# A change to a kernel

A Trainium2 kernel in raw Bass. Each change is traced through the code before it is run; then its result is given, and at the end why.

## The inputs

The reference program's inputs, by name, type and shape:

~~~text
L0_attn_hidden_states: float32 [4, 512, 512]
L0_attn_Wq: float32 [512, 2048]
L0_attn_Wk: float32 [512, 2048]
L0_attn_Wv: float32 [512, 2048]
L0_attn_Wo: float32 [2048, 512]
L0_attn_bo: float32 [512]
L0_ffn_gate_w: float32 [8, 512]
L0_ffn_gate_proj_w: float32 [8, 256, 512]
L0_ffn_up_proj_w: float32 [8, 256, 512]
L0_ffn_down_proj_w: float32 [8, 512, 256]
L0_c: float32 [4, 512]
L0_wmod: float32 [512, 3072]
L1_attn_W_in: float32 [1024, 512]
L1_attn_W_out: float32 [512, 1024]
L1_attn_A_theta: float32 [2, 512, 16]
L1_attn_B_real: float32 [2, 512, 16]
L1_attn_B_imag: float32 [2, 512, 16]
L1_attn_C_real: float32 [2, 512, 16]
L1_attn_C_imag: float32 [2, 512, 16]
L1_attn_norm_w: float32 [512]
L1_ffn_w_gate: float32 [512, 2048]
L1_ffn_w_up: float32 [512, 2048]
L1_ffn_w_down: float32 [2048, 512]
L1_c: float32 [4, 512]
L1_wmod: float32 [512, 3072]
~~~

## The kernel

This version passes the check below. Parts that the changes do not touch are left out, as marked.

~~~python
from contextlib import ExitStack
import concourse.bass as bass
from concourse import mybir
F32 = mybir.dt.float32
F32R = mybir.dt.float32r
BF16 = mybir.dt.bfloat16
I32 = mybir.dt.int32
U32 = mybir.dt.uint32
ALU = mybir.AluOpType
ACT = mybir.ActivationFunctionType
AX_X = mybir.AxisListType.X
P = 128
NB = 4
S = 512
H = 512
NT = S // P
NC = H // P
GA = 8
GE = 8
GD = 4
HD = 64
VW = 2 * HD + 2
# ... lines 23 to 26 left out
HI, LO = 0, 1
# ... lines 28 to 31 left out
NSA, NSB, NSD = 4, 4, 6
BASE_B = NSA * GA
# ... lines 34 to 51 left out
def tail_of(stage, g, b):
    if b > 0:
        return (stage, g, b - 1) if stage != "C" else None
    if isinstance(g, int) and g == 0:
        return {"A": None, "B": ("A", GA - 1, 3), "C": ("B", GE - 1, 3), "D": None}[stage]
    return stage, g - 1, 3
def plan_ring():
    at, n = {("ln", 0, 0): 0, ("ln", 0, 1): NT}, 2 * NT
    for stage, groups in (("A", GA), ("B", GE), ("C", 1), ("D", GD)):
# ... lines 61 to 76 left out
RING = plan_ring()
# ... lines 78 to 105 left out
def build(nc, x_in, wa, wbe, wdn, winout, coef, cT, wmod0, wmod1, gwT, bo, norm_w, out, rows_d):
    with ExitStack() as ctx:
        def sb(name, shape, dt=F32):
            return ctx.enter_context(nc.sbuf_tensor(name, shape, dt))
        def sem(name):
            return ctx.enter_context(nc.semaphore(name))
        x = sb("x", [P, NB * NT, H])
        hT = sb("hT", [P, 2, NC, NB * S], F32R)
        stage = sb("stage", [P, 2, 1024])
        tmp = sb("tmp", [P, 2, S])
        row = sb("row", [P, 2, H])
        xn = sb("xn", [P, NT, H])
        ident = sb("ident", [P, P])
        modc = sb("modc", [P, 4, 2, NC, NB])
        scT = sb("scT", [P, 2, NC, NB])
        cTs = sb("cTs", [P, 2, NC, NB])
        kcoef = sb("kcoef", [P, 8])
# ... lines 123 to 146 left out
        (W1a, mstage) = shared([lambda a: a("W1a", [P, 4096], F32R), lambda a: a("mstage", [P, 4, 1024])])
        hold1 = sb("hold1", [P, 4096])
        W1b = sb("W1b", [P, 4096], F32R)
        (W2, (prow, ptmp)) = shared([lambda a: a("W2", [P, 4096], F32R),
                                     lambda a: (a("prow", [NB, 6, H]), a("ptmp", [NB, 2, H]))])
# ... lines 152 to 171 left out
        M = W1b[:, :].rearrange("p (s c n) -> p s c n", s=2, c=NC)
# ... lines 173 to 175 left out
        bank = [ctx.enter_context(nc.psum_tensor(f"bank{i}", [P, 512], F32)) for i in range(8)]
        TAIL = bank[2:4]
        YB = [0, 1, 4, 5, 6, 7]
# ... lines 179 to 187 left out
        col_done = sem("mod_columns_done")
# ... lines 189 to 198 left out
        split_hi = sem("split_hi")
        split_done = sem("split_done")
        row_full = [sem(f"row_full{i}") for i in range(2)]
        crow_full = [sem(f"crow_full{i}") for i in range(3)]
        ring_full = sem("ring_full")
        ring_read = sem("ring_read")
        ring_done = sem("ring_done")
        ln_chain = sem("ln_chain")
# ... lines 207 to 213 stand in the diff
        kvmm = sem("a_kv_accumulated")
        kvb_hi = sem("a_kvb_hi")
        kvb_lo = sem("a_kvb_lo")
        nn_full = sem("a_norm_num_full")
        r_max = sem("a_norm_clipped")
        r_rec = sem("a_norm_inverted")
        o_num = sem("a_out_normalised")
        o_hi = sem("a_out_hi")
        o_lo = sem("a_out_lo")
        bo_add = sem("a_bias_added")
        bg_full = sem("b_gate_full")
        bu_full = sem("b_up_full")
# ... lines 226 to 230 left out
        m_loaded = [sem(f"m_loaded{i}") for i in range(4)]
        m_scaled = sem("m_scaled")
# ... lines 233 to 243 left out
        du_full = sem("d_up_full")
# ... lines 245 to 254 left out
        def _(sp):
# ... lines 256 to 264 left out
            def raw(n, j, src, size):
                if not (isinstance(n, int) and n < 2):
                    sp.wait_ge(split_done, n - 1)
                sp.dma_start(stage[:, j % 2, 0:size], src).then_inc(stage_full[j % 2], 16)
# ... lines 269 to 301 left out
            def m_load(n):
                if n >= 4:
                    sp.wait_ge(m_used, n - 3)
                else:
                    sp.wait_ge(pj_full, 6 * NB * GA)
# ... lines 307 to 343 left out
        def _(pe):
# ... lines 345 to 359 left out
            def ln_transposes(k, b):
                n0 = RING[("ln", k, b)]
                pe.wait_ge(xn_ready, ln_index(k, b) + 1)
                for c in range(NC):
                    o = ring_slot(n0 + c, (n0 + c) % 2)
                    for t in range(NT):
                        last = pe.transpose(o[:, t * P:(t + 1) * P], xn[:, t, c * P:(c + 1) * P], ident[:, :])
# ... lines 367 to 369 left out
            def router(b):
# ... lines 371 to 374 left out
                for t in range(NT):
                    for c in range(NC):
                        last = mm3(o[:, t * 8:(t + 1) * 8], hcol(c, b, t), lambda s, c=c: gw[:, s, c, :],
# ... lines 378 to 386 left out
            def pro():
                pe.wait_ge(silu_c, 1)
                cols, rows = COL_KIND, ROW_PART
                for n in range(12):
# ... lines 391 to 393 left out
                    if kind in cols:
                        k, sc = 2 * layer + cols[kind] // 2, cols[kind] % 2
                        o = bank[0 if k == 0 else 1]
                        for m in range(NC):
                            at = ((k % 4) * 2 + sc) * 16 + m * NB
                            for c in range(NC):
                                last = pe.matmul(o[:, at:at + NB], w[:, c, m * P:(m + 1) * P],
# ... lines 401 to 413 left out
            def tail_a(g, b, n0):
# ... lines 415 to 418 left out
                for t in range(NT):
                    o = ring_slot(n0 + t, par_of("A", g, b, t))
                    for c in range(2):
                        last = mm3(o[:, :], lambda h, c=c: ot[:, h, c, t * P:(t + 1) * P],
                                   lambda h, c=c: wo[:, h, c, :], c == 0, c == 1)
                    last.then_inc(ring_full, 1)
            def tails(stage_, g, b):
# ... lines 426 to 428 left out
                n0 = ring_before(stage_, g, b)
                {"A": tail_a, "B": tail_b, "D": tail_d}[tail[0]](tail[1], tail[2], n0)
            def step_a(g, b):
# ... lines 432 to 439 left out
                def accumulate(t):
# ... lines 441 to 443 left out
                    for pair in range(2):
                        last = mm3(bank[4][:, pair * VW:(pair + 1) * VW],
# ... lines 446 to 449 left out
                for t in range(NT):
                    if not (first and b == 0 and t < 2):
                        pe.wait_ge(pj_lo, s * 6 + (t - 1))
                    for c in range(NC):
                        last = mm3(bank[t % 2][:, :], hcol(c, b, t), lambda h, c=c: wkv[:, h, c, :],
# ... lines 455 to 460 left out
                for pair in range(2):
                    pe.wait_ge(pj_lo, s * 6 + (3 + pair))
                    for c in range(NC):
                        last = mm3(bank[pair][:, :], lambda h, c=c: wq[:, h, c, pair * P:(pair + 1) * P],
# ... lines 465 to 476 left out
            def tail_b(e, b, n0):
# ... lines 478 to 481 left out
                for t in range(NT):
                    o = ring_slot(n0 + t, par_of("B", e, b, t))
                    for i in range(2):
                        last = mm3(o[:, :], lambda h, i=i: ab[:, h, i, t * P:(t + 1) * P],
                                   lambda h, i=i: Wd[:, h, i, :], i == 0, i == 1)
                    last.then_inc(ring_full, 1)
            def step_b(e, b):
# ... lines 489 to 492 left out
                for i in range(2):
# ... lines 494 to 500 left out
                    for u, o, full in ((0, bank[i], bg_full), (1, bank[4 + i], bu_full)):
                        for c in range(NC):
                            last = mm3(o[:, :], lambda h, c=c: gu[:, i, h, u, c, :], hrow(c, b),
# ... lines 504 to 507 left out
                if first:
                    for n in range(4 * b, 4 * b + 4):
                        half, ic = n // 8, n % 8
                        pe.wait_ge(m_scaled, n + 1)
                        if n == 0:
                            pe.wait_ge(o_lo, 2 * NB * GA)
                        if n == 8:
                            pe.wait_ge(m_lo, 2)
                        for j in range(2):
                            m = 2 * half + j
                            last = pe.matmul(bank[6 + j][:, :], mstage[:, n % 4, m * P:(m + 1) * P],
                                             mstage[:, n % 4, 512:1024], start=ic == 0, stop=ic == 7)
                        last.then_inc(m_used, 1)
            def step_c(b):
                need_h(2, b)
                if b == 0:
                    pe.wait_ge(m_lo, 4)
                    pe.wait_ge(b_p, 2 * NB * GE)
                tails("C", 0, b)
                for t in range(NT):
# ... lines 528 to 530 left out
                    for c in range(NC):
                        last = mm3(bank[YB[n % 6]][:, :], hcol(c, b, t), lambda h, c=c: M[:, h, c, :],
                                   c == 0, c == NC - 1)
                    last.then_inc(y_full, 1)
                extras("C", 0, b)
            def tail_d(g, b, n0):
                s = g * NB + b
                pe.wait_ge(d_lo, s * 4 + 4)
                if b == 0:
                    pe.wait_ge(split_done, g * NSD + (BASE_D + 6))
                for t in range(NT):
                    o = ring_slot(n0 + t, par_of("D", g, b, t))
                    for r in range(4):
                        last = mm3(o[:, :], lambda h, r=r: ad[:, r, h, t * P:(t + 1) * P],
                                   lambda h, r=r: wdd[:, h, r, :], r == 0, r == 3)
                    last.then_inc(ring_full, 1)
            def step_d(g, b):
# ... lines 548 to 553 left out
                for r in range(4):
                    if b == 0:
                        pe.wait_ge(split_done, g * NSD + (BASE_D + r + 1))
                    if not (first and b == 0 and r < 2):
                        pe.wait_ge(d_h, s * 4 + (r - 1))
                    for u, o, full in ((0, bank[r % 2], dg_full), (1, bank[4 + r % 2], du_full)):
                        for c in range(NC):
                            last = mm3(o[:, :], lambda h, c=c: gud[r // 2][:, r % 2, h, u, c, :], hrow(c, b),
                                       c == 0, c == NC - 1)
                        last.then_inc(full, 1)
# ... lines 564 to 569 left out
        def _(act):
            def load_row(stage_, g, b):
                kind = {"A": R_GA0, "B": R_GB0, "D": R_GB1}[stage_]
                if stage_ == "A" and isinstance(g, int) and g == 0:
                    if b == 0:
                        act.wait_ge(rows_stored, 16)
                    if b >= 2:
                        act.wait_ge(ring_read, RING[("tail", "A", 0, b - 2)] + NT)
                elif isinstance(g, int) and g == 0 and b < 2:
                    prev = {"B": ("A", GA - 1), "D": ("B", GE - 1)}[stage_]
                    act.wait_ge(ring_read, RING[("tail", *prev, b + 2)] + NT)
                elif b >= 2:
                    act.wait_ge(ring_read, ring_at(stage_, g, b - 2) + NT)
                elif isinstance(g, int):
                    act.wait_ge(ring_read, RING[("tail", stage_, g - 1, b + 2)] + NT)
                else:
                    act.wait_ge(ring_read, g * (NB * NT) + (RING[("tail", stage_, 0, b + 2)] - NB * NT + NT))
                act.dma_start(row[:, b % 2, :], rows_d[kind, b, :].partition_broadcast(P)) \
                    .then_inc(row_full[b % 2], 16)
            def wsplit(count, j, dst, size):
                act.wait_ge(stage_full[j % 2], count)
                act.activation(dst, stage[:, j % 2, 0:size], ACT.Copy).then_inc(split_hi, 1)
            def split_a(g, j):
                dst = (W1a[:, 0:1024], W1a[:, 1024:2048], W1b[:, 0:1024], W1b[:, 2048:3072])[j]
                wsplit(g * 32 + 16 * (j // 2 + 1), j, dst, 1024)
            def split_b(e, j):
                dst = (W2[:, 0:1024], W2[:, 2048:3072], Wd[:, HI, 0, :], Wd[:, HI, 1, :])[j]
                wsplit(e * 32 + (8 * BASE_B + 16 * (j // 2 + 1)), j, dst, (1024, 1024, 512, 512)[j])
            def split_d(g, j):
                w = (W1a, W1a, W1b, W1b)[j] if j < 4 else None
                dst = w[:, (j % 2) * 2048:(j % 2) * 2048 + 1024] if j < 4 else \
                    W2[:, (j - 4) * 1024:(j - 3) * 1024]
# ... lines 602 to 610 stand in the diff
                act.activation(pe8[:, :, :], lg[:, :, :], ACT.Exp).then_inc(rt_exp, 1)
            def extras(stage_, g, b):
                ln = layernorms(stage_, g, b)
# ... lines 614 to 618 left out
            def pro():
# ... lines 620 to 624 left out
                for j in range(2):
                    split_a(0, j)
                ln_out(0, 0)
                split_a(0, 2)
                split_a(0, 3)
# ... lines 630 to 636 stand in the diff
                    .then_inc(crow_full[which], 16)
            def ln_c_rows(stage_, g, b):
                ln = layernorms(stage_, g, b)
# ... lines 640 to 648 stand in the diff
                    if not (first and b == 0 and t < 2):
                        act.wait_ge(kvmm, s * 4 + (t - 1))
                    act.activation(kt[:, t % 2, HI, :], bank[t % 2][:, 0:256], ACT.Relu)
# ... lines 652 to 658 stand in the diff
                    act.activation(qt[:, HI, pair, :], bank[pair][:, :], ACT.Relu).then_inc(pj_hi, 1)
                act.wait_ge(kvmm, s * 4 + 4)
                if first and b == 0:
                    act.wait_ge(aconst, 1)
                kv = bank[4][:, 0:2 * VW].rearrange("p (a n) -> p a n", a=2)
# ... lines 664 to 697 stand in the diff
                    act.wait_ge(b_p, s * 2 + (i + 1))
                    act.activation(ab[:, HI, i, :], pr[:, i, :], ACT.Copy).then_inc(b_hi, 1)
# ... lines 700 to 710 stand in the diff
                    for j in range(2):
                        m = (b - 1) + j
                        act.wait_ge(m_used, 8 * (m // 2 + 1))
                        act.activation(M[:, HI, m, :], bank[6 + j][:, :], ACT.Copy).then_inc(m_hi, 1)
# ... lines 715 to 731 left out
            def step_d(g, b):
# ... lines 733 to 735 left out
                if first and b == 0:
                    act.wait_ge(y_full, NT * NB)
                    split_d(0, 2)
                    split_d(0, 3)
                for r in range(4):
                    act.wait_ge(dg_full, s * 4 + (r + 1))
                    if first and b == 0 and r == 0:
                        act.wait_ge(ring_done, RING[("tail", "B", GE - 1, 3)] + NT)
# ... lines 744 to 749 stand in the diff
                for r in range(4):
                    if r == 0:
                        act.wait_ge(d_h, s * 4 + 4)
                        if ln:
                            act.wait_ge(ring_full, RING[("ln", *ln)] + NC)
# ... lines 755 to 757 left out
                if tail_of("D", g, b):
                    act.wait_ge(ring_full, ring_before("D", g, b) + NT)
                if first and b == 0:
                    act.wait_ge(c_add, NT * NB)
                for r in range(4):
                    act.wait_ge(d_sp, s * NSP + (NSP - 3 + r))
                    act.activation(ad[:, r, HI, :], hh[:, r, :], ACT.Copy).then_inc(d_hi, 1)
# ... lines 765 to 774 stand in the diff
            def link(ins, sem_, count):
                ins.then_inc(sem_, 1)
                dve.wait_ge(sem_, count)
            chain = {"ln": 0, "p": 0, "rt": 0}
# ... lines 779 to 785 stand in the diff
            def inv_sqrt():
                seq(dve.tensor_scalar(rstd[:, :].bitcast(I32), ve[:, :].bitcast(I32), -0.5, MAGIC,
                                      ALU.mult, ALU.add), "ln")
                for _ in range(3):
                    seq(dve.tensor_tensor(na[:, :], ve[:, :], rstd[:, :], ALU.mult), "ln")
# ... lines 791 to 794 left out
            def ln_stats(k, b, t):
                if t == 0:
# ... lines 797 to 800 left out
                    else:
                        prev = {1: ("A", GA - 1), 2: ("B", GE - 1)}[k]
                        dve.wait_ge(ring_done, RING[("tail", *prev, b)] + NT)
                seq(dve.bn_stats(st6[:, t, :], x[:, b * NT + t, :]), "ln")
                seq(dve.bn_aggr(mv[:, t, :], st6[:, t, :]), "ln")
            def ln_apply(k, b):
# ... lines 807 to 838 stand in the diff
                dve.tensor_tensor(lg[:, :, :], lg[:, :, :], m4[:, 0, :].unsqueeze(2).to_broadcast([P, NT, 8]),
                                  ALU.subtract).then_inc(rt_sub, 1)
                dve.wait_ge(rt_exp, b + 1)
                seq(dve.tensor_reduce(m4[:, 0, :], pe8[:, :, :], AX_X, ALU.add), "rt")
                seq(dve.reciprocal(m4[:, 1, :], m4[:, 0, :]), "rt")
                seq(dve.tensor_tensor(pe8[:, :, :], pe8[:, :, :], m4[:, 1, :].unsqueeze(2).to_broadcast([P, NT, 8]),
# ... lines 845 to 852 left out
                seq(dve.reciprocal(m4[:, 1, :], m4[:, 0, :]), "rt")
                seq(dve.tensor_tensor(sel[:, 0, :, :], sel[:, 0, :, :], sel[:, 1, :, :], ALU.add), "rt")
                seq(dve.tensor_tensor(pe8[:, :, :], pe8[:, :, :], m4[:, 1, :].unsqueeze(2).to_broadcast([P, NT, 8]),
                                      ALU.mult), "rt")
                seq(dve.tensor_tensor(rw[:, b * NT:(b + 1) * NT, :], pe8[:, :, :], sel[:, 0, :, :], ALU.mult), "rt")
# ... lines 858 to 864 stand in the diff
            def pro():
                for e in range(8):
# ... lines 867 to 877 left out
                def columns(n, k, sc):
# ... lines 879 to 881 left out
                    dve.tensor_scalar(modc[:, k, sc, :, :], src, float(sc), None, ALU.add).then_inc(col_done, 1)
                columns(2, 0, 0)
                columns(2, 0, 1)
                def fetch(i, dst):
                    dve.wait_ge(rowp_full, i + 1)
                    ins = dve.tensor_copy(dst, bank[6 + i % 2][0:NB, :])
                    link(ins, rowp_done, i + 1)
                def gate(v, dst, done=None):
# ... lines 890 to 892 left out
                    ins = dve.scalar_tensor_tensor(out=dst, in0=ptmp[:, 1, :], scalar=-1.0, in1=v,
                                                   op0=ALU.add, op1=ALU.mult)
                    if done:
                        ins.then_inc(done, 1)
# ... lines 897 to 915 left out
                    columns(8, k, sc)
                dve.wait_ge(col_full, 8)
# ... lines 918 to 928 stand in the diff
                    ln_stats(*ln, t)
                    if t == NT - 1:
                        ln_apply(*ln)
            def tail_evac(stage_, g, b, t):
                tail = tail_of(stage_, g, b) if stage_ != "end" else ("D", GD - 1, 3)
                if tail is None:
                    return
                n0 = ring_before(stage_, g, b) if stage_ != "end" else RING[("tail", "D", GD - 1, 3)]
                ts, tg, tb = tail
                key = RING[("tail", ts, tg if isinstance(tg, int) else 1, tb)]
                par = (key + t) % 2
# ... lines 940 to 946 stand in the diff
                                             op0=ALU.mult, op1=ALU.mult).then_inc(ring_read, 1)
                elif ts == "A" and isinstance(tg, int) and tg == GA - 1:
                    if t == 0 and tb == 0:
                        dve.wait_ge(bo_loaded, 16)
                    link(dve.tensor_tensor(tmp[:, par, :], TAIL[par][:, :], bor[:, :], ALU.add),
                         bo_add, tb * NT + t + 1)
                    dve.tensor_tensor(tmp[:, par, :], tmp[:, par, :], row[:, tb % 2, :], ALU.mult) \
                        .then_inc(ring_read, 1)
# ... lines 955 to 960 stand in the diff
                    dve.wait_ge(pj_hi, s * 6 + (t + 1))
                    dve.scalar_tensor_tensor(out=kt[:, t % 2, LO, :], in0=bank[t % 2][:, 0:256], scalar=0.0,
                                             in1=kt[:, t % 2, HI, :].bitcast(F32), op0=ALU.max, op1=ALU.subtract)
# ... lines 964 to 975 stand in the diff
                    q = slice(lo, lo + HD)
                    dve.tensor_tensor(kvb[q, LO, :, 0, q], kv[q, :, q], kvb[q, HI, :, 0, q].bitcast(F32),
                                      ALU.subtract)
                    last = dve.tensor_tensor(kvb[q, LO, :, 1, q], kv[q, :, P:P + 1].to_broadcast([HD, 2, HD]),
                                             kvb[q, HI, :, 1, q].bitcast(F32), ALU.subtract)
                last.then_inc(kvb_lo, 1)
                for t in range(NT):
# ... lines 983 to 1015 stand in the diff
                        link(dve.tensor_copy(rwe[:, :], rw[:, :, bass.ds(e, 1)].rearrange("p t a -> p (t a)")),
                             rwe_done, e)
                for i in range(2):
                    dve.wait_ge(b_hi, s * 2 + (i + 1))
                    dve.tensor_tensor(ab[:, LO, i, :], pr[:, i, :], ab[:, HI, i, :].bitcast(F32),
                                      ALU.subtract).then_inc(b_lo, 1)
# ... lines 1022 to 1031 stand in the diff
                            dve.wait_ge(m_hi, m + 1)
                            dve.tensor_tensor(M[:, LO, m, :], bank[6 + j][:, :], M[:, HI, m, :].bitcast(F32),
                                              ALU.subtract).then_inc(m_lo, 1)
            def step_c(b):
# ... lines 1036 to 1042 left out
                seq(dve.tensor_scalar(ve[:, :], ssum[:, :], 1.0 / H, EPS_RMS, ALU.mult, ALU.add), "ln")
                inv_sqrt()
                dve.wait_ge(crow_full[2], 16 * (b + 1))
                for t in range(NT):
                    n = NT * b + t
                    if n >= 2:
                        dve.wait_ge(c_add, n - 1)
# ... lines 1050 to 1056 stand in the diff
                    dve.wait_ge(du_full, s * 4 + (r + 1))
                    dve.wait_ge(d_silu, s * 4 + (r + 1))
                    dve.tensor_tensor(hh[:, r, :], hh[:, r, :], bank[4 + r % 2][:, :], ALU.mult).then_inc(d_h, 1)
                    early("D", g, b, r)
                done = [0]
                def op(ins):
                    done[0] += 1
                    ins.then_inc(d_sp, 1)
# ... lines 1065 to 1106 left out
            def epi():
                for t in range(NT):
                    tail_evac("end", GD - 1, 3, t)
            walk(dve, pro, step_a, step_b, step_c, step_d, epi)
        @block.gpsimd
        def _(pool):
            def lo_part(dst, src, hi):
# ... lines 1114 to 1119 stand in the diff
                off = (2048, 2048, 1024, 1024)[j]
# ... lines 1121 to 1130 stand in the diff
                    w, at = (W1a, W1a, W1b, W1b)[j], (j % 2) * 2048
                    wsplit(n, j, w[:, at + 1024:at + 2048], w[:, at:at + 1024], 1024)
                else:
                    at = (j - 4) * 1024
                    wsplit(n, j, W2[:, 2048 + at:2048 + at + 1024], W2[:, at:at + 1024], 1024)
            def ln_out(k, b):
                n0 = RING[("ln", k, b)]
                for c in range(NC):
                    pool.wait_ge(h_hi, ln_index(k, b) * NC + c + 1)
# ... lines 1140 to 1152 stand in the diff
                    ln_out(*ln)
                rt = routed(stage_, g, b)
                if rt is not None:
                    n = RING[("rt", rt)]
                    pool.wait_ge(ring_read, n + 1)
                    pool.tensor_copy(lg[:, :, :], tmp[:, n % 2, 0:NT * 8].rearrange("p (t e) -> p t e", t=NT)) \
                        .then_inc(ring_done, 1)
            def add_tail(tail, n0):
                ts, tg, tb = tail
                key = RING[("tail", ts, tg if isinstance(tg, int) else 1, tb)]
                for t in range(NT):
                    pool.wait_ge(ring_read, n0 + t + 1)
                    xt = x[:, tb * NT + t, :]
                    pool.tensor_tensor(xt, xt, tmp[:, (key + t) % 2, :], ALU.add).then_inc(ring_done, 1)
# ... lines 1167 to 1170 left out
            def pro():
# ... lines 1172 to 1178 left out
                pool.tensor_copy(gw[:, HI, :, :], gwr[:, :, :]).then_inc(gw_hi_s, 1)
                pool.wait_ge(gw_hi_s, 1)
                lo_part(gw[:, LO, :, :], gwr[:, :, :], gw[:, HI, :, :]).then_inc(gw_ready, 1)
                split_a(0, 0)
                split_a(0, 1)
                ln_out(0, 0)
                split_a(0, 2)
# ... lines 1186 to 1210 stand in the diff
                if b < 2:
                    split_d(0, b)
                for t in range(NT):
                    n = NT * b + t
                    pool.wait_ge(y_read, n + 1)
                    xt = x[:, NT * b + t, :]
                    pool.tensor_tensor(xt, xt, ct[:, n % 2, :], ALU.add).then_inc(c_add, 1)
                extras("C", 0, b)
            def step_d(g, b):
                s = g * NB + b
# ... lines 1221 to 1226 stand in the diff
                    ln_out(*ln)
                for r in range(4):
                    pool.wait_ge(d_hi, s * 4 + (r + 1))
                    lo_part(ad[:, r, LO, :], hh[:, r, :], ad[:, r, HI, :]).then_inc(d_lo, 1)
# ... lines 1231 to 1239 stand in the diff
def kernel(**inputs):
    import numpy as np
    import concourse.bacc as bacc
# ... lines 1243 to 1248 left out
    kv = np.concatenate([wk, wv], axis=3).transpose(2, 0, 1, 3).reshape(GA, P, 2, 1024)
# ... lines 1250 to 1280 left out
~~~

## The check

Each version is built for the chip and then run in the instruction-level simulator with its race detector on. The run must end, and the outputs must be finite and agree with the reference within bounds. A version can fail by a data race, a semaphore race, a deadlock, NaN or inf, wrong values, a read of memory that it has not written, or a refusal by the build. The simulator fills memory that was never written with NaN and refuses most reads of bytes that still belong to an earlier tile. The race detector takes semaphore waits and drains, with what follows from them, as order. Queue order serves between TensorE's matmuls and transposes, except in the row-tile case below; on another engine it does not order a compute instruction's write after an earlier compute instruction's read, whatever the distance. It also counts as data races, when nothing orders them, two engines on one PSUM bank and 32-partition quadrant, reads included; two matmuls from different row tiles of one tiling mode into one bank and quadrant; and two Pool instructions in which different Q7 cores both read or both write the same 16 partitions, the cores being counted from each operand's start partition. A wait on an engine's compute instruction covers its earlier compute instructions. Most reads of SBUF or PSUM bytes last written under another tensor's name are refused, padding included.

## Change 1, to the kernel above

~~~diff
--- before.py
+++ after.py
@@ -207,7 +207,8 @@
         xn_ready = sem("xn_ready")
         h_hi = sem("h_hi")
         pq_mul = sem("pq_mul")
-        pq_chain = sem("pq_chain")
+        pq_sum = sem("pq_sum")
+        pq_add = sem("pq_added")
         pj_full = sem("a_proj_full")
         pj_hi = sem("a_proj_hi")
         pj_lo = sem("a_proj_lo")
@@ -602,9 +603,20 @@
                 wsplit(g * 48 + (8 * BASE_D + 16 * (j // 2 + 1)), j, dst, 1024)
             def ln_out(k, b):
                 n0 = RING[("ln", k, b)]
+                if k < 2:
+                    act.wait_ge(col_done, (2, 8)[k])
+                if n0 > 0:
+                    act.wait_ge(ring_read, n0)
                 for c in range(NC):
-                    act.wait_ge(ring_read, n0 + c + 1)
-                    act.activation(hT[:, HI, c, b * S:(b + 1) * S], tmp[:, (n0 + c) % 2, :], ACT.Copy) \
+                    n = n0 + c
+                    act.wait_ge(ring_full, n + 1)
+                    if n >= 2:
+                        act.wait_ge(ring_done, n - 1)
+                    act.activation(tmp[:, n % 2, :], TAIL[n % 2][:, :], ACT.Identity,
+                                   scale=modc[:, k, 1, c, b:b + 1], bias=modc[:, k, 0, c, b:b + 1]) \
+                        .then_inc(ring_read, 1)
+                    act.wait_ge(ring_read, n + 1)
+                    act.activation(hT[:, HI, c, b * S:(b + 1) * S], tmp[:, n % 2, :], ACT.Copy) \
                         .then_inc(h_hi, 1)
             def router(b):
                 act.wait_ge(rt_sub, b + 1)
@@ -630,7 +642,7 @@
                 ln_out(0, 1)
             def crows(which, b):
                 if b > 0 and which < 2:
-                    act.wait_ge(pq_chain, 8 * b)
+                    act.wait_ge(pq_sum, NT * b)
                 elif b > 0:
                     act.wait_ge(y_read, NT * b)
                 act.dma_start(crow[:, which, :], rows_d[R_P1 + which, b, :].partition_broadcast(P)) \
@@ -640,9 +652,13 @@
                 if ln and ln[0] == 2:
                     crows(0, ln[1])
                     crows(1, ln[1])
+            def out_hi(s, pair):
+                act.wait_ge(o_num, s * 2 + (pair - 1))
+                act.activation(ot[:, HI, pair, :], bank[6 + pair][:, :], ACT.Copy).then_inc(o_hi, 1)
             def step_a(g, b):
                 s = g * NB + b
                 first = isinstance(g, int) and g == 0
+                last = isinstance(g, int) and g == GA - 1
                 load_row("A", g, b)
                 for t in range(NT):
                     act.wait_ge(pj_full, s * 6 + (t + 1))
@@ -652,7 +668,12 @@
                     act.activation(vt[:, t % 2, HI, :, 0:P],
                                    bank[t % 2][:, 256:512].rearrange("p (a n) -> p a n", a=2), ACT.Copy) \
                         .then_inc(pj_hi, 1)
+                if b == 3 and not last:
+                    split_a(g + 1, 0)
+                    split_a(g + 1, 1)
                 for pair in range(2):
+                    if tail_of("A", g, b):
+                        out_hi(s, pair)
                     act.wait_ge(pj_full, s * 6 + (5 + pair))
                     if pair == 0 and not (first and b == 0):
                         act.wait_ge(nn_full, s * 4)
@@ -664,34 +685,34 @@
                 for lo in (0, HD):
                     q = slice(lo, lo + HD)
                     act.activation(kvb[q, HI, :, 0, q], kv[q, :, q], ACT.Copy)
-                    last = act.activation(kvb[q, HI, :, 1, q], kv[q, :, P:P + 1].to_broadcast([HD, 2, HD]), ACT.Copy)
-                last.then_inc(kvb_hi, 1)
+                    ins = act.activation(kvb[q, HI, :, 1, q], kv[q, :, P:P + 1].to_broadcast([HD, 2, HD]), ACT.Copy)
+                ins.then_inc(kvb_hi, 1)
+                if b == 3:
+                    if last:
+                        split_b(0, 0)
+                        split_b(0, 1)
+                    else:
+                        split_a(g + 1, 2)
                 if b == 0 and not first:
                     act.wait_ge(ring_full, ring_before("A", g, b) + NT)
                     split_a(g, 3)
-                for pair in range(2):
-                    act.wait_ge(o_num, s * 2 + (pair + 1))
-                    act.activation(ot[:, HI, pair, :], bank[6 + pair][:, :], ACT.Copy).then_inc(o_hi, 1)
-                if b == 3:
-                    act.wait_ge(pj_full, s * 6 + 6)
-                    if isinstance(g, int) and g == GA - 1:
-                        split_b(0, 0)
-                        split_b(0, 1)
-                    else:
-                        for j in range(3):
-                            split_a(g + 1, j)
                 extras("A", g, b)
             def step_b(e, b):
                 s = e * NB + b
                 first = isinstance(e, int) and e == 0
                 load_row("B", e, b)
                 if first and b == 0:
-                    act.wait_ge(o_lo, 2 * NB * GA)
+                    for pair in range(2):
+                        out_hi(NB * GA, pair)
+                    act.wait_ge(kvmm, NT * NB * GA)
                 for i in range(2):
                     act.wait_ge(bg_full, s * 2 + (i + 1))
                     if not (first and b == 0):
                         act.wait_ge(b_p, s * 2 + (i - 1))
                     act.activation(sg[:, i, :], bank[i][:, :], ACT.Silu).then_inc(b_silu, 1)
+                    if b == 3 and not (isinstance(e, int) and e == GE - 1):
+                        act.wait_ge(bu_full, s * 2 + (i + 1))
+                        split_b(e + 1, i)
                 if tail_of("B", e, b):
                     act.wait_ge(ring_full, ring_before("B", e, b) + NT)
                 for i in range(2):
@@ -700,11 +721,6 @@
                 if b == 0:
                     split_b(e, 2)
                     split_b(e, 3)
-                if b == 3:
-                    act.wait_ge(bu_full, s * 2 + 2)
-                    if not (isinstance(e, int) and e == GE - 1):
-                        split_b(e + 1, 0)
-                        split_b(e + 1, 1)
                 ln_c_rows("B", e, b)
                 extras("B", e, b)
                 if first and b in (1, 3):
@@ -744,6 +760,9 @@
                     if not (first and b == 0):
                         act.wait_ge(d_lo, s * 4 + (r - 3))
                     act.activation(hh[:, r, :], bank[r % 2][:, :], ACT.Silu).then_inc(d_silu, 1)
+                    if b == 3 and not (isinstance(g, int) and g == GD - 1):
+                        act.wait_ge(du_full, s * 4 + (r + 1))
+                        split_d(g + 1, r)
                 ln = layernorms("D", g, b)
                 if ln:
                     ln_out(*ln)
@@ -765,10 +784,6 @@
                 if b == 0:
                     split_d(g, 4)
                     split_d(g, 5)
-                if b == 3 and not (isinstance(g, int) and g == GD - 1):
-                    act.wait_ge(du_full, s * 4 + 4)
-                    for j in range(4):
-                        split_d(g + 1, j)
             walk(act, pro, step_a, step_b, step_c, step_d, lambda: None)
         @block.vector
         def _(dve):
@@ -779,7 +794,9 @@
             def seq(ins, which):
                 chain[which] += 1
                 link(ins, {"ln": ln_chain, "p": pchain, "rt": rt_chain}[which], chain[which])
-            def take(n, par):
+            def take(n, par, after_act=False):
+                if after_act:
+                    dve.wait_ge(ring_read, n)
                 dve.wait_ge(ring_full, n + 1)
                 if not (isinstance(n, int) and n < 2):
                     dve.wait_ge(ring_done, n - 1)
@@ -807,32 +824,29 @@
                 seq(dve.tensor_scalar(ve[:, :], mv[:, :, 1], EPS, None, ALU.add), "ln")
                 inv_sqrt()
                 n = ln_index(k, b)
+                if n > 0:
+                    dve.wait_ge(ring_full, RING[("ln", (n - 1) // NB, (n - 1) % NB)] + NC)
                 if k == 2 and b > 0:
-                    dve.wait_ge(pq_chain, 8 * b)
+                    dve.wait_ge(pq_add, NT * b)
                 if k == 3 and b == 0:
-                    dve.wait_ge(pq_chain, 8 * NB)
+                    dve.wait_ge(pq_add, NT * NB)
                 for t in range(NT):
                     last = dve.tensor_scalar(xn[:, t, :], x[:, b * NT + t, :], mv[:, t, 0:1], rstd[:, t:t + 1],
                                              ALU.subtract, ALU.mult)
                 last.then_inc(xn_ready, 1)
-            def ln_evac(k, b):
-                n0 = RING[("ln", k, b)]
-                if k == 0:
-                    dve.wait_ge(col_done, 2)
-                elif k == 1:
-                    dve.wait_ge(col_done, 8)
-                for c in range(NC):
-                    n = n0 + c
-                    take(n, n % 2)
-                    dve.tensor_scalar(tmp[:, n % 2, :], TAIL[n % 2][:, :], modc[:, k, 1, c, b:b + 1],
-                                      modc[:, k, 0, c, b:b + 1], ALU.mult, ALU.add).then_inc(ring_read, 1)
+            def ln_gated(k, b):
                 if k == 2:
+                    dve.wait_ge(ring_full, RING[("ln", k, b)] + NC)
                     dve.wait_ge(crow_full[0], 16 * (b + 1))
+                    dve.wait_ge(crow_full[1], 16 * (b + 1))
                     for t in range(NT):
                         dve.tensor_tensor(xn[:, t, :], xn[:, t, :], crow[:, 0, :], ALU.mult).then_inc(pq_mul, 1)
+                    for t in range(NT):
+                        dve.wait_ge(pq_mul, NT * b + t + 1)
+                        dve.tensor_tensor(xn[:, t, :], xn[:, t, :], crow[:, 1, :], ALU.add).then_inc(pq_sum, 1)
             def router(b):
                 n = RING[("rt", b)]
-                take(n, n % 2)
+                take(n, n % 2, True)
                 dve.tensor_copy(tmp[:, n % 2, 0:NT * 8], TAIL[n % 2][:, 0:NT * 8]).then_inc(ring_read, 1)
                 dve.wait_ge(ring_done, n + 1)
                 seq(dve.tensor_reduce(m4[:, 0, :], lg[:, :, :], AX_X, ALU.max), "rt")
@@ -858,7 +872,7 @@
             def late(stage_, g, b):
                 ln = layernorms(stage_, g, b)
                 if ln:
-                    ln_evac(*ln)
+                    ln_gated(*ln)
                 rt = routed(stage_, g, b)
                 if rt is not None:
                     router(rt)
@@ -918,11 +932,9 @@
                 dve.memset(kvb[:, :, :, :, :].bitcast(F32), 0.0)
                 dve.memset(vt[:, :, HI, :, P:VW].bitcast(F32), 1.0)
                 dve.memset(vt[:, :, LO, :, P:VW].bitcast(F32), 0.0).then_inc(aconst, 1)
-                ln_evac(0, 0)
                 for t in range(NT):
                     ln_stats(0, 1, t)
                 ln_apply(0, 1)
-                ln_evac(0, 1)
             def early(stage_, g, b, t):
                 ln = layernorms(stage_, g, b)
                 if ln:
@@ -940,7 +952,7 @@
                 if t == 0:
                     rn0 = {"A": 0, "B": NB * GA, "D": NB * (GA + GE)}[ts]
                     dve.wait_ge(row_full[tb % 2], tg * 32 + (8 * rn0 + 16 * (tb // 2 + 1)))
-                take(n0 + t, par)
+                take(n0 + t, par, t == 0)
                 if ts == "B":
                     dve.scalar_tensor_tensor(out=tmp[:, par, :], in0=TAIL[par][:, :],
                                              scalar=rwe[:, tb * NT + t:tb * NT + t + 1], in1=row[:, tb % 2, :],
@@ -955,6 +967,18 @@
                 else:
                     dve.tensor_tensor(tmp[:, par, :], TAIL[par][:, :], row[:, tb % 2, :], ALU.mult) \
                         .then_inc(ring_read, 1)
+            def invert(s, pair):
+                dve.wait_ge(r_max, s * 2 + (pair - 1))
+                dve.reciprocal(rr[:, pair, :], rr[:, pair, :]).then_inc(r_rec, 1)
+            def normalise(s, pair):
+                dve.wait_ge(nn_full, s * 4 + (pair - 1))
+                dve.wait_ge(r_rec, s * 2 + (pair - 1))
+                dve.tensor_tensor(bank[6 + pair][:, :], bank[6 + pair][:, :], rr[:, pair, :], ALU.mult) \
+                    .then_inc(o_num, 1)
+            def out_lo(s, pair):
+                dve.wait_ge(o_hi, s * 2 + (pair - 1))
+                dve.tensor_tensor(ot[:, LO, pair, :], bank[6 + pair][:, :],
+                                  ot[:, HI, pair, :].bitcast(F32), ALU.subtract).then_inc(o_lo, 1)
             def step_a(g, b):
                 s = g * NB + b
                 for t in range(NT):
@@ -964,12 +988,16 @@
                     dve.tensor_tensor(vt[:, t % 2, LO, :, 0:P],
                                       bank[t % 2][:, 256:512].rearrange("p (a n) -> p a n", a=2),
                                       vt[:, t % 2, HI, :, 0:P].bitcast(F32), ALU.subtract).then_inc(pj_lo, 1)
+                    if tail_of("A", g, b):
+                        (invert if t < 2 else normalise)(s, t % 2)
                     early("A", g, b, t)
                 for pair in range(2):
                     dve.wait_ge(pj_hi, s * 6 + (5 + pair))
                     dve.scalar_tensor_tensor(out=qt[:, LO, pair, :], in0=bank[pair][:, :], scalar=0.0,
                                              in1=qt[:, HI, pair, :].bitcast(F32), op0=ALU.max,
                                              op1=ALU.subtract).then_inc(pj_lo, 1)
+                    if tail_of("A", g, b):
+                        out_lo(s, pair)
                 dve.wait_ge(kvb_hi, s + 1)
                 kv = bank[4][:, 0:2 * VW].rearrange("p (a n) -> p a n", a=2)
                 for lo in (0, HD):
@@ -983,33 +1011,44 @@
                     tail_evac("A", g, b, t)
                 for pair in range(2):
                     dve.wait_ge(nn_full, s * 4 + (pair + 1))
+                    if tail_of("A", g, b):
+                        dve.wait_ge(o_num, s * 2)
                     dve.tensor_scalar(rr[:, pair, :], bank[(5, 4)[pair]][:, :], 1e-6, None, ALU.max) \
                         .then_inc(r_max, 1)
-                for pair in range(2):
-                    dve.wait_ge(r_max, s * 2 + (pair + 1))
-                    dve.reciprocal(rr[:, pair, :], rr[:, pair, :]).then_inc(r_rec, 1)
-                for pair in range(2):
-                    dve.wait_ge(nn_full, s * 4 + (pair + 3))
-                    dve.wait_ge(r_rec, s * 2 + (pair + 1))
-                    dve.tensor_tensor(bank[6 + pair][:, :], bank[6 + pair][:, :], rr[:, pair, :], ALU.mult) \
-                        .then_inc(o_num, 1)
-                for pair in range(2):
-                    dve.wait_ge(o_hi, s * 2 + (pair + 1))
-                    dve.tensor_tensor(ot[:, LO, pair, :], bank[6 + pair][:, :],
-                                      ot[:, HI, pair, :].bitcast(F32), ALU.subtract).then_inc(o_lo, 1)
+                if isinstance(g, int) and g == GA - 1 and b == 3:
+                    split_b(0, 0)
+                    split_b(0, 1)
                 late("A", g, b)
+            def split_b(e, i):
+                n = e * NSB + (BASE_B + i)
+                dve.wait_ge(split_hi, n + 1)
+                dve.wait_ge(split_done, n)
+                dve.tensor_tensor(W2[:, i * 2048 + 1024:(i + 1) * 2048], stage[:, i, :],
+                                  W2[:, i * 2048:i * 2048 + 1024].bitcast(F32), ALU.subtract) \
+                    .then_inc(split_done, 1)
             def step_b(e, b):
                 s = e * NB + b
+                if isinstance(e, int) and e == 0 and b == 0:
+                    for part in (invert, normalise, out_lo):
+                        for pair in range(2):
+                            part(NB * GA, pair)
                 for i in range(2):
                     dve.wait_ge(bu_full, s * 2 + (i + 1))
                     dve.wait_ge(b_silu, s * 2 + (i + 1))
                     if not (isinstance(e, int) and e == 0 and b == 0):
                         dve.wait_ge(b_lo, s * 2 + (i - 1))
                     dve.tensor_tensor(pr[:, i, :], sg[:, i, :], bank[4 + i][:, :], ALU.mult).then_inc(b_p, 1)
+                    if b == 3 and not (isinstance(e, int) and e == GE - 1):
+                        split_b(e + 1, i)
                     early("B", e, b, 2 * i)
                     early("B", e, b, 2 * i + 1)
                 for t in range(NT):
                     tail_evac("B", e, b, t)
+                if isinstance(e, int) and e == 0:
+                    for n in range(4 * b, 4 * b + 4):
+                        dve.wait_ge(m_loaded[n % 4], 16 * (n // 4 + 1))
+                        dve.tensor_scalar(mstage[:, n % 4, 512:1024], mstage[:, n % 4, 512:1024],
+                                          kcoef[:, n % 8:n % 8 + 1], None, ALU.mult).then_inc(m_scaled, 1)
                 if b == 0:
                     if not (isinstance(e, int) and e == 0):
                         dve.wait_ge(ring_read, ring_before("B", e, b) + NT)
@@ -1022,10 +1061,6 @@
                 late("B", e, b)
                 if isinstance(e, int) and e == 0:
                     seq(dve.tensor_copy(rwe[:, b * NT:(b + 1) * NT], rw[:, b * NT:(b + 1) * NT, 0]), "rt")
-                    for n in range(4 * b, 4 * b + 4):
-                        dve.wait_ge(m_loaded[n % 4], 16 * (n // 4 + 1))
-                        dve.tensor_scalar(mstage[:, n % 4, 512:1024], mstage[:, n % 4, 512:1024],
-                                          kcoef[:, n % 8:n % 8 + 1], None, ALU.mult).then_inc(m_scaled, 1)
                     if b in (1, 3):
                         for j in range(2):
                             m = (b - 1) + j
@@ -1050,7 +1085,7 @@
                     dve.scalar_tensor_tensor(out=ct[:, n % 2, :], in0=bank[YB[n % 6]][:, :],
                                              scalar=rstd[:, t:t + 1], in1=crow[:, 2, :], op0=ALU.mult,
                                              op1=ALU.mult).then_inc(y_read, 1)
-                ln_evac(*ln)
+                ln_gated(*ln)
             def step_d(g, b):
                 s = g * NB + b
                 for r in range(4):
@@ -1114,6 +1149,8 @@
                 return pool.tensor_tensor(dst, src, hi.bitcast(F32), ALU.subtract)
             def wsplit(n, j, lo, hi, size):
                 pool.wait_ge(split_hi, n + 1)
+                if not (isinstance(n, int) and n == 0):
+                    pool.wait_ge(split_done, n)
                 lo_part(lo, stage[:, j % 2, 0:size], hi).then_inc(split_done, 1)
             def split_a(g, j):
                 w, at = ((W1a, 0), (W1a, 1024), (W1b, 0), (W1b, 2048))[j]
@@ -1121,10 +1158,7 @@
                 wsplit(g * NSA + j, j, w[:, at + off:at + off + 1024], w[:, at:at + 1024], 1024)
             def split_b(e, j):
                 n = e * NSB + (BASE_B + j)
-                if j < 2:
-                    wsplit(n, j, W2[:, j * 2048 + 1024:(j + 1) * 2048], W2[:, j * 2048:j * 2048 + 1024], 1024)
-                else:
-                    wsplit(n, j, Wd[:, LO, j - 2, :], Wd[:, HI, j - 2, :], 512)
+                wsplit(n, j, Wd[:, LO, j - 2, :], Wd[:, HI, j - 2, :], 512)
             def split_d(g, j):
                 n = g * NSD + (BASE_D + j)
                 if j < 4:
@@ -1140,13 +1174,10 @@
                     hs = slice(b * S, (b + 1) * S)
                     lo_part(hT[:, LO, c, hs], tmp[:, (n0 + c) % 2, :], hT[:, HI, c, hs]).then_inc(ring_done, 1)
                 if k == 2:
-                    pool.wait_ge(crow_full[1], 16 * (b + 1))
                     for t in range(NT):
-                        pool.wait_ge(pq_mul, NT * b + t + 1)
-                        pool.tensor_tensor(xn[:, t, :], xn[:, t, :], crow[:, 1, :], ALU.add).then_inc(pq_chain, 1)
-                        pool.wait_ge(pq_chain, 8 * b + 2 * t + 1)
+                        pool.wait_ge(pq_sum, NT * b + t + 1)
                         xt = x[:, b * NT + t, :]
-                        pool.tensor_tensor(xt, xt, xn[:, t, :], ALU.add).then_inc(pq_chain, 1)
+                        pool.tensor_tensor(xt, xt, xn[:, t, :], ALU.add).then_inc(pq_add, 1)
             def extras(stage_, g, b):
                 ln = layernorms(stage_, g, b)
                 if ln:
@@ -1186,25 +1217,18 @@
                 split_a(0, 3)
                 ln_out(0, 1)
             def step_a(g, b):
+                if b == 3 and not (isinstance(g, int) and g == GA - 1):
+                    for j in range(3):
+                        split_a(g + 1, j)
                 tails("A", g, b)
                 if b == 0 and not (isinstance(g, int) and g == 0):
                     split_a(g, 3)
-                if b == 3:
-                    if isinstance(g, int) and g == GA - 1:
-                        split_b(0, 0)
-                        split_b(0, 1)
-                    else:
-                        for j in range(3):
-                            split_a(g + 1, j)
                 extras("A", g, b)
             def step_b(e, b):
                 tails("B", e, b)
                 if b == 0:
                     split_b(e, 2)
                     split_b(e, 3)
-                if b == 3 and not (isinstance(e, int) and e == GE - 1):
-                    split_b(e + 1, 0)
-                    split_b(e + 1, 1)
                 extras("B", e, b)
             def step_c(b):
                 tails("C", 0, b)
@@ -1221,6 +1245,9 @@
                 if isinstance(g, int) and g == 0 and b == 0:
                     split_d(0, 2)
                     split_d(0, 3)
+                if b == 3 and not (isinstance(g, int) and g == GD - 1):
+                    for j in range(4):
+                        split_d(g + 1, j)
                 ln = layernorms("D", g, b)
                 tails("D", g, b)
                 if ln:
@@ -1231,9 +1258,6 @@
                 if b == 0:
                     split_d(g, 4)
                     split_d(g, 5)
-                if b == 3 and not (isinstance(g, int) and g == GD - 1):
-                    for j in range(4):
-                        split_d(g + 1, j)
             def epi():
                 add_tail(("D", GD - 1, 3), RING[("tail", "D", GD - 1, 3)])
             walk(pool, pro, step_a, step_b, step_c, step_d, epi)
~~~

### Trace

1. The diff, in order.
- Semaphores: `pq_chain` becomes `pq_sum` and `pq_add`.
- ACT `ln_out`: ACT now evacuates the layernorm (LN) items from `TAIL` (banks 2, 3) to `tmp` and increments `ring_read`.
- ACT `crows`: waits on `pq_sum`.
- ACT `out_hi` (banks 6, 7, `ot`, `o_hi`): moves to the next step; `split_a`, `split_b` and `split_d` are issued earlier.
- ACT `step_b` start: `out_hi` and a `kvmm` wait replace the `o_lo` wait.
- DVE: `take(after_act)`, an xn guard in `ln_apply`, `ln_gated` for `ln_evac`, deferred `invert`/`normalise`/`out_lo`, DVE `split_b` for j<2, earlier `m_scaled`.
- Pool: a `split_done` wait in `wsplit`, splits before tails, only one add for k=2.

2. `ring_read` has two incrementing engines. Can their increments swap? ACT runs `act.wait_ge(ring_read, n0)` before an LN of four items. LN(0,0) has n0=0 and nothing before it; LN(0,1) has n0=4, ACT's own increments. DVE runs `dve.wait_ge(ring_read, n)` in the router and at t=0 of each tail. So every change of engine waits for the full previous count, and within a run the increments are from one engine. The order is total; Pool's `ring_read >= n+1` names one item.

3. `tmp` and `TAIL` in ACT's LN. For c=2 (n = n0+2), ACT waits `ring_done >= n-1`. Pool increments item n-2 after `h_hi`, so both ACT's copy and Pool's read of that slot are over. For c=0 and 1 the slot belonged to a tail or router item, whose `ring_done` is Pool's read. The copy to hT reads `tmp` after `ring_read >= n+1`, so the same-engine read after write has a wait. The bank is read after `ring_full >= n+1`. DVE's next tail at t=0 touches its bank after `ring_read >= n`, so no bank is shared at once.

4. `modc` operands: `(2, 8)[k]` on `col_done`. `columns(2,0,0)` and `columns(2,0,1)` give 2; four k by two gives 8. ACT meets 8 at k=1, so k=2 and 3 are covered. A [P,1] fp32 scale and bias is what ACTIVATE takes.

5. xn. `ln_evac` used to order DVE after the transposes. Its replacement is `dve.wait_ge(ring_full, RING[previous ln] + NC)` in `ln_apply`; for LN(0,1) that is 4. For k=2, `ln_gated` waits for its own LN's `ring_full` before overwriting xn, multiplies, waits `pq_mul >= 4b+t+1`, and adds. Pool waits `pq_sum >= 4b+t+1`, adds to x, increments `pq_add`. Reuse of xn waits `NT * b`, and 16 for LN(3,0). Crow rows 0 and 1 are reloaded after `pq_sum >= 4b`, when DVE has read both. Closed.

6. Deferred attention, s=1. DVE `invert(1,0)` waits `r_max >= 1`; `normalise(1,0)` waits `nn_full >= 3` and `r_rec >= 1`; ACT `out_hi(1,0)` waits `o_num >= 1`; `out_lo(1,0)` waits `o_hi >= 1`. For pair 1 the counts are 2, 4 and 2. These are step 0's values. A middle s=13 gives 25, 51, 25, 25. In `step_b(0,0)`, s=32: `r_max` 63 and 64, `nn_full` 127 and 128. `tail_of` is None only at (0,0), and that skip is balanced by step B. `rr` is rewritten after `o_num >= s*2`, when normalise has read it.

7. Is `ot` overwritten while PE reads it? ACT's write of step s-1's data follows `o_num`, hence `nn_full` 3 of step s-1. The old kernel's `nn_full` 3 of a step also covers the read by that step's tail where the tail precedes the numerator on PE, and DVE's `tail_evac` took that tail's `ring_full` before `o_num` in every step with a tail. The tail likely precedes the numerator on PE, and the old step-s-1 tail is over. The numerator of step s writes banks 6, 7; a preceding tail that needs the new `ot` must follow `o_lo`, which ends DVE's reads. The exact PE lines 465 to 476 are left out.

8. Does PE wait for `o_lo` too early? DVE produces it after `pj_hi` of the q pairs. ACT's and DVE's tail handling sits after `kvb_hi` and `kvb_lo`, which fits tails after the q projections; DVE's `out_lo` comes before `kvb_lo`, so PE's numerator is not starved. The wait in `accumulate` (lines 441 to 443) is left out; `r_max` and `r_rec` of the earlier step are both available before PE needs q. No printed line forms a cycle.

9. Pool's split-first order, g=0, b=3. Pool waits `split_hi` 5, 6, 7 before adding tail (0,2). ACT issues 5 and 6 after `pj_full >= 22` (kv weights read), 7 after `pj_full >= 24` and `kvmm`. DVE may stall at tail t=2 on `ring_done`, but `kvb_lo`, `o_num`, `o_lo` are already issued. SP's raw load n=6 needs `split_done >= 5`, Pool's first split. The chain unwinds. g=7 takes no such split.

10. D, b=3: ACT's `split_d(g+1, r)` follows `du_full >= s*4+r+1`, so both matmul groups of slice r have read it, and `gud[r//2][:, r % 2]` is that slice. ACT's `d_lo >= s*4+(r-3)` reaches at most s*4, prior-step Pool work, so Pool waiting on `split_hi` first closes no loop. SP's load j=2 waits only for j=0.

11. `split_done` from Pool and DVE. For e=0, DVE's j=0 waits `split_done >= 32`, j=1 waits 33, Pool's j=2 waits 34. All increments are serial. For e=1 in `step_b(0,3)`, DVE waits 36, supplied by Pool's j=3 in b=0. DVE writes W2's low part after `bu_full >= s*2+i+1` in the same loop trip; ACT writes the high part after its own `bu_full` wait. Slot i of W2 is what `gu[:, i, ...]` names. At (7,3) the old `prow` bytes are safe, as ACT waited `rows_stored` and DVE waits `split_hi`. The inputs are fp32 SBUF, legal on VectorE.

12. ACT's removed `o_lo >= 64` before `sg`. `out_hi(32,1)` waits `o_num` 64, which implies `nn_full` 128 and all earlier PE reads; `kvmm >= 128` repeats that. DVE's only later old-stage work is `out_lo`, on `ot` and banks 6, 7. `ot` is still read by tail A(7,3) later, in both versions, so `sg` cannot lie there. `ab` is written after the tail's `ring_full`. PE's first M matmul waits `o_lo >= 64`.

13. `m_scaled` ahead of `late`. For b=1, n=4..7 need `m_used` 1..4, all from step (0,0); for b=3, n=15 needs 12, reached at the end of step (0,2). No dependence on the same step's `late`.

14. Are ACT's waits in C and D later than before? Formerly ACT waited `ring_read >= n0+1` after DVE's evacuation; now only `n0`, plus PE's `ring_full` and Pool's `ring_done`. DVE's old `take` made the same `ring_done` demand. In `ln_out` nothing stronger is placed ahead of ACT's later work.

15. No fault follows from the printed lines. The riskiest new access is ACT writing `tmp[:, n % 2, :]` and counting `ring_read` beside DVE; `act.wait_ge(ring_read, n0)`, `ring_done >= n-1` and `take(..., t == 0)` close it. The remaining doubt is the unseen PE order around tails and `accumulate`, where a deadlock could hide. The forecast is a pass.

Verdict before the run: it passes the check (chance of passing: 80 in 100).

### Result

The version passed the check.

## Why change 1 passed

A near version failed with a data race:

~~~text
RaceCondition: Single-core race (core 0)
WRITE(xn) without proper synchronization with prior op READ(xn) which is PE instruction #153, but this WRITE is only synchronized with PE instructions through #152.
Prior Instruction I-508 :  PE Matmult wait:S[xn_ready]>=1 out=[dt.float32@bank2_set:[[512, 128], [1, 128]]] in=[dt.float32@ident_set:[[128, 128], [1, 128]], dt.float32@xn_set:[[2048, 128], [1, 128]]] start_tensor_calc=True stop_tensor_calc=True is_transpose=True tile_size=(128, 128) tile_position=(0, 0) 
[cut]
~~~

From that version to this one:

~~~diff
--- before.py
+++ after.py
@@ -825,4 +825,6 @@
                 inv_sqrt()
                 n = ln_index(k, b)
+                if n > 0:
+                    dve.wait_ge(ring_full, RING[("ln", (n - 1) // NB, (n - 1) % NB)] + NC)
                 if k == 2 and b > 0:
                     dve.wait_ge(pq_add, NT * b)
~~~

The delicate place is the reuse of `xn`. In the kernel before the change, DVE's `ln_evac(0, 0)` stood before `ln_apply(0, 1)`, and its `take` waited on `ring_full` for all four transposed chunks. The change gives that evacuation to ACT, so this DVE wait goes with it.

Its replacement stands in `ln_apply`: `dve.wait_ge(ring_full, RING[("ln", (n - 1) // NB, (n - 1) % NB)] + NC)`. For LN(0,1), n = 1 and the count is 0 + 4 = 4. PE then has finished every transpose of LN(0,0) before DVE rewrites `xn`.

The near version lacks just these lines. Its message names a PE transpose that waits `xn_ready>=1`, reads `xn_set` and is PE instruction #153, while the write is synchronized only through #152. The read is therefore LN(0,0)'s; the write is likely LN(0,1)'s `ln_apply`, since the message does not name it. The deciding rule comes from the stated check and the message: a write needs a wait that covers the earlier read on another engine. The Trainium skill's architecture overview agrees that engines synchronize only through semaphores.

For k == 2, `ln_gated` waits for its own layernorm's `ring_full`, and `pq_add` guards the next reuse.

On a chip. No chip run of this version is shown, and a pass in the simulator leaves that open.

The trace in hindsight. The forecast was right, and step 5 decided it: it quotes the `ring_full` wait and its value 4, although step 15 ranked `tmp` and `ring_read` as riskier.

Step 3, "the slot belonged to a tail or router item": for LN(0,1), items 4 and 5 follow LN(0,0)'s items 2 and 3; `ring_done` still covers them.

Step 12, "DVE's only later old-stage work is `out_lo`": `step_b(0, 0)` also evacuates tail A(7,3).

Step 14, "now only `n0`": ACT also waits `ring_read` n + 1, raised by its own activation, and `col_done` for k < 2.

Steps 7 and 8 rested on PE lines left out; the pass settles their doubts, an overwrite of `ot` in step 7 and a deadlock in step 8, for the simulator.

To carry over. When an evacuation moves to another engine, check which source-buffer reuse its waits also protected on the old engine, and that a wait there still covers the last reader, as `ring_full` does for `xn` here.
